# A change to a kernel

A Trainium2 kernel in raw Bass. Each change is traced through the code before it is run; then its result is given, and at the end why.

## The inputs

From the reference program:

~~~python
kernel_name = 'mk_recurrent_d1_jaxref_r2_96d178'
~~~

The reference program's inputs, by name, type and shape:

~~~text
L0_attn_x: float32 [8, 1024, 512]
L0_attn_local_qkv_w: float32 [512, 384]
L0_attn_sparse_qkv_w: float32 [512, 384]
L0_attn_memory_bank: float32 [64, 128]
L0_attn_memory_proj_w: float32 [512, 128]
L0_attn_mem_out_w: float32 [256, 128]
L0_attn_mem_out_b: float32 [128]
L0_attn_pred_in_w: float32 [512, 128]
L0_attn_pred_in_b: float32 [128]
L0_attn_pred1_w: float32 [128, 256]
L0_attn_pred1_b: float32 [256]
L0_attn_pred2_w: float32 [256, 128]
L0_attn_pred2_b: float32 [128]
L0_attn_warboss_w: float32 [512, 512]
L0_attn_warboss_b: float32 [512]
L0_ffn_w1: float32 [512, 2048]
L0_ffn_b1: float32 [2048]
L0_ffn_w2: float32 [2048, 512]
L0_ffn_b2: float32 [512]
~~~

## The kernel

This version passes the check below. Parts that the changes do not touch are left out, as marked.

~~~python
from contextlib import ExitStack
import concourse.bass as bass
from concourse import mybir
F32 = mybir.dt.float32
F32R = mybir.dt.float32r
I32 = mybir.dt.int32
ALU = mybir.AluOpType
ACT = mybir.ActivationFunctionType
AX_X = mybir.AxisListType.X
P = 128
B, S, D = 8, 1024, 512
HD, MEM = 128, 64
WIDTH = 2048
KT = D // P
HALF = 512
TILES = S // P
HTILES = HALF // P
CH = WIDTH // P
TOPK = max(1, int(S * 0.1))
ROUNDS = (TOPK + 7) // 8
SCALE = HD ** -0.5
EPS = 1e-5
LOWEST = -3.0e38
RSQRT_SEED = float(0x5F3759DF)
NEWTON = 4
MP, PI, QL, QS, KL, KS, VL, VS = range(8)
JOBS = ["mp", "pi", "ql", "ms", "p1a", "p1b", "qs", "wt", "kl", "ret", "p2", "ks",
        "tr0", "tr1", "tr2", "tr3", "v01", "v23", "mo"]
NJ = len(JOBS)
BANKS = 8
U_KS, U_KL, U_VL, U_VS = 0, 2, 4, 6
T_QL, T_QS, T_MEM, T_PRED = range(4)
def wait_alone(eng, sem, value, passed):
    eng.wait_ge(sem, value)
    eng.sem_inc(passed, 1)
def product(nc, out, w_hi, w_lo, x_hi, x_lo, first, last):
    nc.tensor.matmul(out, w_hi, x_hi, start=first, stop=False)
    nc.tensor.matmul(out, w_hi, x_lo, start=False, stop=False)
    return nc.tensor.matmul(out, w_lo, x_hi, start=False, stop=last)
def build(nc, x, w, out):
    xnT_d = nc.dram_tensor("xnT_scratch", [2 * B, P, KT, HALF], F32)
    kv_d = nc.dram_tensor("kv_scratch", [B, P, 8, HALF], F32)
    tile_d = nc.dram_tensor("tile_scratch", [B * TILES, P, 4, P], F32)
    with ExitStack() as outer:
        def sb(name, shape, dt):
            return outer.enter_context(nc.sbuf_tensor(name, shape, dt))
# ... lines 47 to 56 left out
def stage1(nc, x, w, xnT_d, kv_d, tile_d, ident, ww_hi, ww_lo, rows_hi, rows_lo, pick, w2, b1):
    XP, PIN, WT, RET = range(4)
    LO = ["xp", "pin", "gelu", "wt", "ret"]
    KV_SLOT = {"ks": 0, "kl": 1}
    LN_STEPS = 4 + 4 * NEWTON
    PER = 2 * NJ
    SM_LOADS = 9
    WQ_LOADS = 8
    with ExitStack() as ctx:
        def sb(name, shape, dt):
            return ctx.enter_context(nc.sbuf_tensor(name, shape, dt))
        def sem(name):
            return ctx.enter_context(nc.semaphore(name))
# ... lines 70 to 106 left out
        ps = ctx.enter_context(nc.psum_tensor("ps1", [P, BANKS, 512], F32))
# ... lines 108 to 133 left out
        def done(n, name):
            return KT + n * NJ + JOBS.index(name) + 1
        def bank(hh, name):
            return (KT + hh * NJ + JOBS.index(name)) % BANKS
# ... lines 138 to 145 left out
        def lo(n, name):
            return n * len(LO) + LO.index(name) + 1
        def first(n):
            return isinstance(n, int) and n == 0
        with nc.Block() as block:
            @block.sync
            def _(sp):
# ... lines 153 to 166 left out
                def steps(b):
                    for hh in range(2):
# ... lines 169 to 171 left out
                        sp.dma_start(xin[:, :, :],
                                     x[bass.ds(nb, 1), nh * HALF:(nh + 1) * HALF, :]
                                     .rearrange("a (t p) d -> p (a t) d", p=P)).then_inc(x_in, 16)
                        sp.wait_ge(bank_read, KT if first(n) else done(n - 1, "tr3"))
                        sp.dma_start(xnT_d[bass.ds(n, 1), :, :, :].rearrange("a p k n -> p (a k) n"),
                                     xnT[:, :, :]).then_inc(xnT_st, 16)
# ... lines 178 to 208 left out
                def column(name):
                    return w[name].rearrange("(p a) -> p a", a=1)
# ... lines 211 to 292 left out
            def _(dve):
                def subtract(out, value, hi):
                    return nc.vector.tensor_tensor(out, value, hi.bitcast(F32), ALU.subtract)
                def layer_norm(n):
                    if not first(n):
                        nc.vector.sem_clear(ln_step)
                    dve.wait_ge(x_in, 16 * (n + 1))
                    step = [0]
                    def link(ins):
                        ins.then_inc(ln_step, 1)
                        step[0] = step[0] + 1
                        dve.wait_ge(ln_step, step[0])
                    for t in range(HTILES):
                        last = nc.vector.bn_stats(stats[:, t, :], xin[:, t, :])
                    link(last)
                    for t in range(HTILES):
                        last = nc.vector.bn_aggr(mv[:, t, :], stats[:, t, :])
                    link(last)
                    link(nc.vector.tensor_scalar(var[:, :], mv[:, :, 1], EPS, None, ALU.add))
                    link(nc.vector.tensor_scalar(rstd[:, :].bitcast(I32), var[:, :].bitcast(I32),
                                                 -0.5, RSQRT_SEED, ALU.mult, ALU.add))
                    for _ in range(NEWTON):
                        link(nc.vector.tensor_tensor(nt[:, :], rstd[:, :], rstd[:, :], ALU.mult))
                        link(nc.vector.tensor_tensor(nt[:, :], nt[:, :], var[:, :], ALU.mult))
                        link(nc.vector.tensor_scalar(nt[:, :], nt[:, :], -0.5, 1.5, ALU.mult, ALU.add))
                        link(nc.vector.tensor_tensor(rstd[:, :], rstd[:, :], nt[:, :], ALU.mult))
                    for t in range(HTILES):
                        last = nc.vector.tensor_scalar(xn[:, t, :], xin[:, t, :], mv[:, t, 0:1],
                                                       rstd[:, t:t + 1], ALU.subtract, ALU.mult)
                    last.then_inc(xn_ready, 1)
                layer_norm(0)
                for k in range(2 * KT):
                    dve.wait_ge(w_in[k], 16 * WQ_LOADS if k < KT else 16)
                    hi, lo_, src = ((wp_hi[:, k, :], wp_lo[:, k, :], wload[:, :]) if k < KT else
                                    (ww_hi[:, k - KT, :], ww_lo[:, k - KT, :], wload[:, 0:D]))
# ... lines 328 to 346 left out
                def steps(b):
                    for hh in range(2):
# ... lines 349 to 359 left out
                        for t in range(HTILES):
                            last = nc.vector.tensor_scalar(we[:, t, :], we[:, t, :], einv[:, t:t + 1], None, ALU.mult)
                        last.then_inc(wn_ready, 1)
                        layer_norm(n + 1)
                        dve.wait_ge(bank_read, done(n, "p1b"))
                        nc.vector.tensor_copy(gelu_hi[:, :, :], gelu[:, :, :]).then_inc(ghi_ready, 1)
                        dve.wait_ge(ghi_ready, n + 1)
                        subtract(gelu_lo[:, :, :], gelu[:, :, :], gelu_hi[:, :, :]).then_inc(lo_ready, 1)
                        dve.wait_ge(bank_read, done(n, "wt"))
                        subtract(act_lo[0:MEM, WT, :], act32[0:MEM, WT % 2, :], act_hi[0:MEM, WT, :]).then_inc(lo_ready, 1)
                        dve.wait_ge(bank_read, done(n, "ret"))
                        subtract(act_lo[:, RET, :], act32[:, RET % 2, :], act_hi[:, RET, :]).then_inc(lo_ready, 1)
                        for k in range(KT):
                            dve.wait_ge(bank_read, done(n, f"tr{k}"))
# ... lines 374 to 383 left out
                def transposes(k, bk):
                    for t in range(HTILES):
                        last = nc.tensor.transpose(ps[:, bk, t * P:(t + 1) * P], xn[:, t, k * P:(k + 1) * P],
                                                   ident[:, :])
                    return last
# ... lines 389 to 457 left out
def stage2(nc, x, w, xnT_d, kv_d, tile_d, ident, ww_hi, ww_lo, rows_hi, rows_lo, pick, w2, b1, out):
    HC = CH // HTILES
    BC = 2 * CH
    GAP = 4
    with ExitStack() as ctx:
        def sb(name, shape, dt):
            return ctx.enter_context(nc.sbuf_tensor(name, shape, dt))
        def sem(name):
            return ctx.enter_context(nc.semaphore(name))
# ... lines 467 to 483 left out
        sc = sb("sc", [P, 2, S], F32)
        work = sb("work", [P, S], F32)
        m8 = sb("m8", [P, 8], F32)
        nms = sb("nms", [P, 2], F32)
# ... lines 488 to 491 left out
        prob = sb("prob", [P, 2, S], F32)
        pT = sb("pT", [P, 2, 512], F32)
# ... lines 494 to 501 left out
        scores = ctx.enter_context(nc.psum_tensor("scores", [P, S], F32))
        hid = ctx.enter_context(nc.psum_tensor("hid", [P, HALF], F32))
        o = ctx.enter_context(nc.psum_tensor("o", [P, D], F32))
        acc = ctx.enter_context(nc.psum_tensor("acc", [P, HTILES, D], F32))
# ... lines 506 to 513 left out
        kv_h, kv_l = sem("kv_h"), sem("kv_l")
        xn_h, xn_l = sem("xn_h"), sem("xn_l")
        tl_h, tl_l = sem("tl_h"), sem("tl_l")
        h_h, h_l = sem("h_h"), sem("h_l")
        pT_h, pT_l = sem("pT_h"), sem("pT_l")
# ... lines 519 to 526 left out
        sc_ready = sem("sc_ready")
        tanh_ready = sem("tanh_ready")
        mix_ready = sem("mix_ready")
        es_ready = sem("es_ready")
# ... lines 531 to 533 left out
        nms_ready = sem("nms_ready")
# ... lines 535 to 543 left out
        STEPS = 2 * ROUNDS - 1
        def known_first(v, least):
            return isinstance(v, int) and v < least
        with nc.Block() as block:
            @block.sync
            def _(sp):
                def load_w1(C, c):
                    if not known_first(C, 2):
                        sp.wait_ge(w1_l, C - 1)
                    sp.dma_start(w1[:, c % 2, :, :], w["w1"].rearrange("(k p) n -> p k n", p=P)
                                 [:, :, (c % CH) * P:(c % CH + 1) * P]).then_inc(w1_in[c % 2], 16)
                def load_kv(g, u, b):
                    if not known_first(g, 2):
                        sp.wait_ge(kv_l, g - 1)
                    sp.dma_start(kv[:, u % 2, :], kv_d[bass.ds(b, 1), :, u, :]
                                 .rearrange("a p n -> p (a n)")).then_inc(kv_in[u % 2], 16)
                def load_xn(g, k, h):
                    if not known_first(g, 2):
                        sp.wait_ge(xn_l, g - 1)
                    sp.dma_start(xnT[:, k % 2, :], xnT_d[bass.ds(h, 1), :, k, :]
                                 .rearrange("a p n -> p (a n)")).then_inc(xn_in[k % 2], 16)
                def load_tl(m, src):
                    if not known_first(m, 1):
                        wait_alone(sp, tl_l, m, sp_passed)
                    sp.dma_start(tl[:, :, :], tile_d[bass.ds(src, 1), :, :, :]
                                 .rearrange("a p s n -> p (a s) n")).then_inc(tl_in, 16)
# ... lines 570 to 580 left out
                def load_x(m, b, T):
                    if not known_first(m, 2):
                        wait_alone(sp, fin_ready, m - 1, sp_passed)
                    sp.dma_start(xin[:, T % 2, :], x[bass.ds(b, 1), T * P:(T + 1) * P, :]
                                 .rearrange("a p n -> p (a n)")).then_inc(xr_in[T % 2], 16)
                def store(m, b, T):
                    wait_alone(sp, fin_ready, m + 1, sp_passed)
                    sp.dma_start(out[bass.ds(b, 1), T * P:(T + 1) * P, :].rearrange("a p n -> p (a n)"),
                                 gate[:, T % HTILES, :]).then_inc(out_st[T % HTILES], 16)
                def slots(b):
                    nb = (b + 1) & (B - 1)
                    for T in range(TILES):
                        m, C, t = b * TILES + T, b * BC + T * HC, T % HTILES
                        pb, pT = (b, 0) if T >= HTILES else (b - 1, HTILES)
                        pm = m - t - HTILES
                        some = not known_first(m, HTILES)
                        load_w1(C + 4, T * HC + 4)
                        load_tl(m + 1, m + 1 if T < TILES - 1 else nb * TILES)
                        if t == 1 and some:
                            store(pm + 3, pb, pT + 3)
                        if t == 2:
                            load_x(m - 2, b, T - 2)
                            load_x(m - 1, b, T - 1)
                        if T == 0:
                            load_kv(8 * b + GAP, U_VL, b)
                            load_kv(8 * b + GAP + 1, U_VL + 1, b)
                        if T == 1:
                            load_kv(8 * b + GAP + 2, U_VS, b)
                            load_kv(8 * b + GAP + 3, U_VS + 1, b)
                        if T == TILES - 1:
                            load_kv(8 * b + GAP + 4, U_KS, nb)
                            load_kv(8 * b + GAP + 5, U_KS + 1, nb)
                        if t == HTILES - 1:
                            hh = T // HTILES
                            g = KT * (2 * b + hh + 1)
                            nh = 2 * b + 1 if hh == 0 else 2 * nb
                            load_xn(g, 0, nh)
                            load_xn(g + 1, 1, nh)
                        if t == 0 and some:
                            load_x(pm + 2, pb, pT + 2)
                            store(pm, pb, pT)
                        load_w1(C + 5, T * HC + 5)
                        if t == 0 and some:
                            load_x(pm + 3, pb, pT + 3)
                            store(pm + 1, pb, pT + 1)
                        load_w1(C + 6, T * HC + 6)
                        if T == TILES - 1:
                            load_kv(8 * b + GAP + 6, U_KL, nb)
                            load_kv(8 * b + GAP + 7, U_KL + 1, nb)
                        if t == 0 and some:
                            store(pm + 2, pb, pT + 2)
                        load_w1(C + 7, T * HC + 7)
                        if t == HTILES - 1:
                            load_xn(g + 2, 2, nh)
                            load_xn(g + 3, 3, nh)
                slots(0)
                with sp.Fori(1, B) as b:
                    slots(b)
                for T in range(HTILES, TILES):
# ... lines 640 to 649 left out
            def _(act):
                def hi(out_, src, ready):
                    return nc.scalar.activation(out_, src, ACT.Copy).then_inc(ready, 1)
                def split_w1(C, c):
                    act.wait_ge(w1_in[c % 2], 8 * (C - c % 2) + 16)
                    hi(w1_hi[:, c % 2, :, :], w1[:, c % 2, :, :], w1_h)
                def split_kv(g, u):
                    act.wait_ge(kv_in[u % 2], 8 * (g - u % 2) + 16)
                    hi(kv_hi[:, u, :], kv[:, u % 2, :], kv_h)
                def split_xn(g, k):
                    act.wait_ge(xn_in[k % 2], 8 * (g - k % 2) + 16)
                    hi(xnT_hi[:, k, :], xnT[:, k % 2, :], xn_h)
                def split_tl(m, parity):
                    act.wait_ge(tl_in, 16 * m + 16)
                    hi(tl_hi[:, parity, :, :], tl[:, :, :], tl_h)
                def sparse_scores(m, parity):
                    act.wait_ge(ss_done, m + 1)
                    if not known_first(m, 2):
                        act.wait_ge(masked, m - 1)
                    nc.scalar.activation(sc[:, parity, :], scores[:, :], ACT.Copy, scale=SCALE).then_inc(sc_ready, 1)
                def chunk(C, c):
                    act.wait_ge(f1_done, C + 1)
                    if not known_first(C, 2):
                        act.wait_ge(h_l, C - 1)
                        act.wait_ge(f2_done, C - 1)
                    bias = b1[:, c % CH:c % CH + 1]
                    nc.scalar.activation(h32[:, c % 2, :], hid[:, :], ACT.Relu, bias=bias)
                    nc.scalar.activation(h_hi[:, c % 2, :], hid[:, :], ACT.Relu, bias=bias).then_inc(h_h, 1)
                    hi(w2_hi[:, c % 2, :], w2[:, c % CH, :], w2_h)
                    split_w1(C + 2, c + 2)
                def transposed(i):
                    act.wait_ge(tr_done, i + 1)
                    for j in range(2):
                        if not known_first(i, 1):
                            act.wait_ge(pT_l, 2 * i - 1 + j)
                        c = slice(j * 512, (j + 1) * 512)
                        nc.scalar.activation(pT[:, j, :], scores[:, c], ACT.Copy)
                        nc.scalar.activation(pT_hi[:, c], scores[:, c], ACT.Copy).then_inc(pT_h, 1)
                def head_out(i, head):
                    act.wait_ge(pv_done, i + 1)
                    nc.scalar.activation(at[:, head, :], o[:, 0:P], ACT.Copy)
                    nc.scalar.activation(at_hi[:, head, :], o[:, 0:P], ACT.Copy).then_inc(at_h, 1)
                def gates(h):
                    act.wait_ge(f2_done, CH * (h + 1))
                    for t in range(HTILES):
                        if not known_first(h, 1):
                            act.wait_ge(out_st[t], 16 * h)
                        nc.scalar.activation(gate[:, t, :], acc[:, t, :], ACT.Tanh, scale=0.5).then_inc(tanh_ready, 1)
                def mix(m, t):
                    act.wait_ge(mix_done, m + 1)
                    if not known_first(m, HTILES):
                        act.wait_ge(prod_ready, m - HTILES + 1)
                    nc.scalar.activation(mixed[:, t, :], o[:, :], ACT.Copy, scale=0.5).then_inc(mix_ready, 1)
                split_tl(0, 0)
                split_kv(0, U_KS)
                split_kv(1, U_KS + 1)
                split_w1(0, 0)
                split_w1(1, 1)
                sparse_scores(0, 0)
                for k in range(KT):
                    split_xn(k, k)
                split_kv(2, U_KL)
                split_kv(3, U_KL + 1)
                def sparse_end(m):
                    act.wait_ge(invs_ready, m + 1)
                    nc.scalar.activation(prob[:, 1, :], prob[:, 1, :], ACT.Copy, scale=inv[:, 1:2]).then_inc(pr_ready, 1)
                    transposed(2 * m + 1)
                def slots(b):
                    for T in range(TILES):
                        m, C, c = b * TILES + T, b * BC + T * HC, T * HC
                        h = 2 * b + T // HTILES
                        if T % HTILES == 0 and not known_first(m, 1):
                            gates(h - 1)
                        chunk(C, c)
                        if T == 1:
                            split_kv(8 * b + GAP + 2, U_VS)
                            split_kv(8 * b + GAP + 3, U_VS + 1)
                        if not known_first(m, 1):
                            sparse_end(m - 1)
                        chunk(C + 1, c + 1)
                        if T == 0:
                            split_kv(8 * b + GAP, U_VL)
                            split_kv(8 * b + GAP + 1, U_VL + 1)
                        if T == TILES - 1:
                            split_kv(8 * b + GAP + 4, U_KS)
                            split_kv(8 * b + GAP + 5, U_KS + 1)
                        if not known_first(m, 1):
                            head_out(2 * m - 1, 1)
                        act.wait_ge(nms_ready, m + 1)
                        nc.scalar.activation(prob[:, 1, :], sc[:, T % 2, :], ACT.Exp, bias=nms[:, T % 2:T % 2 + 1])\
                            .then_inc(es_ready, 1)
                        if not known_first(m, 1):
                            mix(m - 1, (T - 1) % HTILES)
                        chunk(C + 2, c + 2)
                        split_tl(m + 1, (T + 1) % 2)
                        act.wait_ge(nml_ready, m + 1)
                        nc.scalar.activation(prob[:, 0, :], scores[:, :], ACT.Exp, bias=nml[:, :], scale=SCALE,
                                             accum_out=sums[:, 0:1]).then_inc(el_ready, 1)
                        act.wait_ge(invl_ready, m + 1)
                        nc.scalar.activation(prob[:, 0, :], prob[:, 0, :], ACT.Copy, scale=inv[:, 0:1])\
                            .then_inc(pr_ready, 1)
                        chunk(C + 3, c + 3)
                        if T % HTILES == HTILES - 1:
                            for k in range(2):
                                split_xn(KT * (h + 1) + k, k)
                        transposed(2 * m)
                        sparse_scores(m + 1, (T + 1) % 2)
                        if T % HTILES == HTILES - 1:
                            for k in range(2, KT):
                                split_xn(KT * (h + 1) + k, k)
                        if T == TILES - 1:
                            split_kv(8 * b + GAP + 6, U_KL)
                            split_kv(8 * b + GAP + 7, U_KL + 1)
                        head_out(2 * m, 0)
                slots(0)
                with act.Fori(1, B) as b:
                    slots(b)
                gates(2 * B - 1)
                sparse_end(B * TILES - 1)
                head_out(2 * B * TILES - 1, 1)
                mix(B * TILES - 1, HTILES - 1)
            @block.gpsimd
            def _(pool):
                def lo(out_, value, hi_, ready):
                    return nc.gpsimd.tensor_tensor(out_, value, hi_.bitcast(F32), ALU.subtract).then_inc(ready, 1)
                def split_w1(C, c):
                    pool.wait_ge(w1_h, C + 1)
                    lo(w1_lo[:, c % 2, :, :], w1[:, c % 2, :, :], w1_hi[:, c % 2, :, :], w1_l)
                def split_kv(g, u):
                    pool.wait_ge(kv_h, g + 1)
                    lo(kv_lo[:, u, :], kv[:, u % 2, :], kv_hi[:, u, :], kv_l)
                def split_xn(g, k):
                    pool.wait_ge(xn_h, g + 1)
                    lo(xnT_lo[:, k, :], xnT[:, k % 2, :], xnT_hi[:, k, :], xn_l)
                def split_tl(m, parity):
                    pool.wait_ge(tl_h, m + 1)
                    lo(tl_lo[:, parity, :, :], tl[:, :, :], tl_hi[:, parity, :, :], tl_l)
                def chunk(C, c):
                    pool.wait_ge(h_h, C + 1)
                    lo(h_lo[:, c % 2, :], h32[:, c % 2, :], h_hi[:, c % 2, :], h_l)
                    pool.wait_ge(w2_h, C + 1)
                    lo(w2_lo[:, c % 2, :], w2[:, c % CH, :], w2_hi[:, c % 2, :], w2_l)
                    split_w1(C + 2, c + 2)
                def transposed(i):
                    for j in range(2):
                        pool.wait_ge(pT_h, 2 * i + j + 1)
                        lo(pT_lo[:, j * 512:(j + 1) * 512], pT[:, j, :], pT_hi[:, j * 512:(j + 1) * 512], pT_l)
                def head_out(i, head):
                    pool.wait_ge(at_h, i + 1)
                    lo(at_lo[:, head, :], at[:, head, :], at_hi[:, head, :], at_l)
                def residual(m, T):
                    t = T % HTILES
                    pool.wait_ge(gate_ready, m + 1)
                    pool.wait_ge(mix_ready, m + 1)
                    nc.gpsimd.tensor_tensor(gate[:, t, :], gate[:, t, :], mixed[:, t, :], ALU.mult)\
                        .then_inc(prod_ready, 1)
                    pool.wait_ge(prod_ready, m + 1)
                    pool.wait_ge(xr_in[T % 2], 8 * (m - T % 2) + 16)
                    nc.gpsimd.tensor_tensor(gate[:, t, :], gate[:, t, :], xin[:, T % 2, :], ALU.add)\
                        .then_inc(fin_ready, 1)
# ... lines 810 to 816 left out
                split_kv(2, U_KL)
                split_kv(3, U_KL + 1)
                def slots(b):
                    for T in range(TILES):
                        m, C, c = b * TILES + T, b * BC + T * HC, T * HC
                        h, t = 2 * b + T // HTILES, T % HTILES
                        finish = t == 0 and not known_first(m, HTILES)
                        pm, pT = m - HTILES, (T - HTILES) % TILES
                        chunk(C, c)
                        if T == 1:
                            split_kv(8 * b + GAP + 2, U_VS)
                            split_kv(8 * b + GAP + 3, U_VS + 1)
                        if not known_first(m, 1):
                            transposed(2 * m - 1)
                        if finish:
                            residual(pm, pT)
                        chunk(C + 1, c + 1)
                        if finish:
                            residual(pm + 1, pT + 1)
                        if T == 0:
                            split_kv(8 * b + GAP, U_VL)
                            split_kv(8 * b + GAP + 1, U_VL + 1)
                        if T == TILES - 1:
                            split_kv(8 * b + GAP + 4, U_KS)
                            split_kv(8 * b + GAP + 5, U_KS + 1)
                        if not known_first(m, 1):
                            head_out(2 * m - 1, 1)
                        chunk(C + 2, c + 2)
                        split_tl(m + 1, (T + 1) % 2)
                        if finish:
                            residual(pm + 2, pT + 2)
                        chunk(C + 3, c + 3)
                        if finish:
                            residual(pm + 3, pT + 3)
                        if T % HTILES == HTILES - 1:
                            for k in range(2):
                                split_xn(KT * (h + 1) + k, k)
                        transposed(2 * m)
                        if T % HTILES == HTILES - 1:
                            for k in range(2, KT):
                                split_xn(KT * (h + 1) + k, k)
                        if T == TILES - 1:
                            split_kv(8 * b + GAP + 6, U_KL)
                            split_kv(8 * b + GAP + 7, U_KL + 1)
                        head_out(2 * m, 0)
                slots(0)
                with pool.Fori(1, B) as b:
                    slots(b)
                transposed(2 * B * TILES - 1)
                head_out(2 * B * TILES - 1, 1)
                for T in range(HTILES, TILES):
                    residual((B - 1) * TILES + T, T)
            @block.vector
            def _(dve):
                def apply_threshold(m, parity):
                    dve.wait_ge(es_ready, m + 1)
                    nc.vector.scalar_tensor_tensor(out=prob[:, 1, :], in0=sc[:, parity, :],
                                                   scalar=m8[:, (TOPK - 1) % 8:(TOPK - 1) % 8 + 1],
# ... lines 875 to 878 left out
                def gates(h):
                    for t in range(HTILES):
                        dve.wait_ge(tanh_ready, HTILES * h + t + 1)
                        nc.vector.scalar_tensor_tensor(out=gate[:, t, :], in0=gate[:, t, :], scalar=1.0,
                                                       in1=acc[:, t, :], op0=ALU.add, op1=ALU.mult)\
                            .then_inc(gate_ready, 1)
                def full_max(m):
                    dve.wait_ge(sl_done, m + 1)
                    nc.vector.tensor_reduce(mxl[:, :], scores[:, :], AX_X, ALU.max).then_inc(nml_step, 1)
                    dve.wait_ge(nml_step, m + 1)
                    nc.vector.tensor_scalar(nml[:, :], mxl[:, :], -SCALE, None, ALU.mult).then_inc(nml_ready, 1)
                def full_inverse(m):
                    dve.wait_ge(el_ready, m + 1)
                    nc.vector.reciprocal(inv[:, 0:1], sums[:, 0:1]).then_inc(invl_ready, 1)
                def search(m, T, b):
                    done = 1 + STEPS * T
                    dve.wait_ge(step, done)
                    wait_alone(dve, sc_ready, m + 1, dve_passed)
                    for r in range(ROUNDS):
                        src = sc[:, T % 2, :] if r == 0 else work[:, :]
                        nc.vector.max(m8[:, :], src).then_inc(step, 1)
                        dve.wait_ge(step, done + 2 * r + 1)
                        if r == 0:
                            nc.vector.tensor_scalar(nms[:, T % 2:T % 2 + 1], m8[:, 0:1], -1.0, None, ALU.mult)\
                                .then_inc(nms_ready, 1)
                        if r < ROUNDS - 1:
                            nc.vector.match_replace(work[:, :], m8[:, :], src, LOWEST).then_inc(step, 1)
                            dve.wait_ge(step, done + 2 * r + 2)
                        if r == 1 and T % HTILES == 0 and not known_first(m, 1):
                            gates(2 * b + T // HTILES - 1)
                        if r == 7:
                            full_max(m)
                        if r == 8:
                            full_inverse(m)
                def slots(b):
                    for T in range(TILES):
                        m = b * TILES + T
                        if not known_first(m, 1):
                            apply_threshold(m - 1, (T - 1) % 2)
                        if T == 0:
                            if not known_first(m, 1):
                                nc.vector.sem_clear(step)
                            nc.vector.memset(m8[:, :], LOWEST).then_inc(step, 1)
                        search(m, T, b)
# ... lines 923 to 926 left out
                gates(2 * B - 1)
            @block.tensor
            def _(pe):
                def f1(C, c):
                    pe.wait_ge(w1_l, C + 1)
                    if not known_first(C, 1):
                        pe.wait_ge(h_h, C)
                    for k in range(KT):
                        last = product(nc, hid[:, :], w1_hi[:, c % 2, k, :], w1_lo[:, c % 2, k, :],
                                       xnT_hi[:, k, :], xnT_lo[:, k, :], k == 0, k == KT - 1)
                    last.then_inc(f1_done, 1)
                def f2(C, c, h):
                    pe.wait_ge(h_l, C + 1)
                    pe.wait_ge(w2_l, C + 1)
                    start = c % CH == 0
                    if start and not known_first(C, 1):
                        pe.wait_ge(gate_ready, HTILES * h)
                    for t in range(HTILES):
                        last = product(nc, acc[:, t, :], h_hi[:, c % 2, t * P:(t + 1) * P],
                                       h_lo[:, c % 2, t * P:(t + 1) * P], w2_hi[:, c % 2, :], w2_lo[:, c % 2, :],
                                       start, False)
                        if c % CH == CH - 1:
                            nc.tensor.matmul(acc[:, t, :], pick[:, 1, :], rows_hi[:, :], start=False, stop=False)
                            last = nc.tensor.matmul(acc[:, t, :], pick[:, 1, :], rows_lo[:, :], start=False, stop=True)
                    last.then_inc(f2_done, 1)
                def head_scores(parity, slot, unit, done):
                    for j in range(2):
                        last = product(nc, scores[:, j * 512:(j + 1) * 512], tl_hi[:, parity, slot, :],
                                       tl_lo[:, parity, slot, :], kv_hi[:, unit + j, :], kv_lo[:, unit + j, :],
                                       True, True)
                    last.then_inc(done, 1)
                def transposes(i, head):
                    pe.wait_ge(pr_ready, i + 1)
                    for j in range(TILES):
                        last = nc.tensor.transpose(scores[:, j * P:(j + 1) * P], prob[:, head, j * P:(j + 1) * P],
                                                   ident[:, :])
                    last.then_inc(tr_done, 1)
                def head_out(i, unit):
                    pe.wait_ge(pT_l, 2 * i + 2)
                    for j in range(TILES):
                        u, c = unit + j // HTILES, slice((j % HTILES) * P, (j % HTILES + 1) * P)
                        last = product(nc, o[:, 0:P], kv_hi[:, u, c], kv_lo[:, u, c], pT_hi[:, j * P:(j + 1) * P],
                                       pT_lo[:, j * P:(j + 1) * P], j == 0, j == TILES - 1)
                    last.then_inc(pv_done, 1)
                def sparse_head_out(m, b_kv):
                    pe.wait_ge(at_h, 2 * m + 1)
                    pe.wait_ge(kv_l, b_kv)
                    head_out(2 * m + 1, U_VS)
                def mix(m, parity):
                    pe.wait_ge(at_l, 2 * m + 2)
                    for j in range(2):
                        product(nc, o[:, :], at_hi[:, j, :], at_lo[:, j, :], ww_hi[:, j, :], ww_lo[:, j, :],
                                j == 0, False)
                    for j in (T_MEM, T_PRED):
                        product(nc, o[:, :], tl_hi[:, parity, j, :], tl_lo[:, parity, j, :], ww_hi[:, j, :],
                                ww_lo[:, j, :], False, False)
                    nc.tensor.matmul(o[:, :], pick[:, 0, :], rows_hi[:, :], start=False, stop=False)
                    nc.tensor.matmul(o[:, :], pick[:, 0, :], rows_lo[:, :], start=False, stop=True)\
                        .then_inc(mix_done, 1)
                def sparse_scores(m, parity, kv_count):
                    pe.wait_ge(tl_l, m + 1)
                    if kv_count is not None:
                        pe.wait_ge(kv_l, kv_count)
                    head_scores(parity, T_QS, U_KS, ss_done)
                sparse_scores(0, 0, 2)
                def slots(b):
                    for T in range(TILES):
                        m, C, c = b * TILES + T, b * BC + T * HC, T * HC
                        h, t = 2 * b + T // HTILES, T % HTILES
                        if t == 0:
                            pe.wait_ge(xn_l, KT * (h + 1))
                        f1(C, c)
                        pe.wait_ge(sc_ready, m + 1)
                        if not known_first(m, 1):
                            transposes(2 * m - 1, 1)
                        if t > 0:
                            f2(C - 1, c - 1, h)
                        f1(C + 1, c + 1)
                        if not known_first(m, 1):
                            sparse_head_out(m - 1, 8 * b + GAP + (4 if T > 0 else 0))
                        f2(C, c, h)
                        if not known_first(m, 1):
                            mix(m - 1, (T + 1) % 2)
                            pe.wait_ge(pT_h, 4 * m)
                        if T == 0:
                            pe.wait_ge(kv_l, 8 * b + GAP)
                        head_scores(T % 2, T_QL, U_KL, sl_done)
                        f1(C + 2, c + 2)
                        f2(C + 1, c + 1, h)
                        f1(C + 3, c + 3)
                        transposes(2 * m, 0)
                        f2(C + 2, c + 2, h)
                        pe.wait_ge(pT_h, 4 * m + 2)
                        sparse_scores(m + 1, (T + 1) % 2, 8 * b + GAP + 6 if T == TILES - 1 else None)
                        if not known_first(m, 1):
                            pe.wait_ge(mix_ready, m)
                        if T == 0:
                            pe.wait_ge(kv_l, 8 * b + GAP + 2)
                        head_out(2 * m, U_VL)
                        if t == HTILES - 1:
                            f2(C + 3, c + 3, h)
                slots(0)
                with pe.Fori(1, B) as b:
                    slots(b)
                m = B * TILES - 1
                pe.wait_ge(sc_ready, m + 2)
                transposes(2 * m + 1, 1)
                sparse_head_out(m, 8 * B + GAP)
                mix(m, m % 2)
def program(nc, ins, out):
    names = {n.removeprefix("L0_attn_").removeprefix("L0_ffn_"): a for n, a in ins.items()}
    build(nc, names["x"], names, out)
_OUT = ((B, S, D), "float32")
_ORDER = ["L0_attn_x", "L0_attn_local_qkv_w", "L0_attn_sparse_qkv_w", "L0_attn_memory_bank",
# ... lines 1041 to 1043 left out
def kernel(**inputs):
# ... lines 1045 to 1050 left out
    for name in _ORDER:
        a = _np.ascontiguousarray(inputs[name])
        arrays[f"in_{name}"] = a
        args[name] = nc.dram_tensor(f"in_{name}", a.shape, _mybir.dt.from_np(a.dtype), kind="ExternalInput").ap()
    shape, dtype = _OUT
    out = nc.dram_tensor("out_0", shape, _mybir.dt.from_np(_np.dtype(dtype)), kind="ExternalOutput").ap()
# ... lines 1057 to 1060 left out
~~~

## The check

Each version is built for the chip and then run in the instruction-level simulator with its race detector on. The run must end, and the outputs must be finite and agree with the reference within bounds. A version can fail by a data race, a semaphore race, a deadlock, NaN or inf, wrong values, a read of memory that it has not written, or a refusal by the build. The simulator fills memory that was never written with NaN and refuses most reads of bytes that still belong to an earlier tile.

## Change 1, to the kernel above

~~~diff
--- before.py
+++ after.py
@@ -360,13 +360,13 @@
                         for t in range(HTILES):
                             last = nc.vector.tensor_scalar(we[:, t, :], we[:, t, :], einv[:, t:t + 1], None, ALU.mult)
                         last.then_inc(wn_ready, 1)
-                        layer_norm(n + 1)
                         dve.wait_ge(bank_read, done(n, "p1b"))
                         nc.vector.tensor_copy(gelu_hi[:, :, :], gelu[:, :, :]).then_inc(ghi_ready, 1)
                         dve.wait_ge(ghi_ready, n + 1)
                         subtract(gelu_lo[:, :, :], gelu[:, :, :], gelu_hi[:, :, :]).then_inc(lo_ready, 1)
                         dve.wait_ge(bank_read, done(n, "wt"))
                         subtract(act_lo[0:MEM, WT, :], act32[0:MEM, WT % 2, :], act_hi[0:MEM, WT, :]).then_inc(lo_ready, 1)
+                        layer_norm(n + 1)
                         dve.wait_ge(bank_read, done(n, "ret"))
                         subtract(act_lo[:, RET, :], act32[:, RET % 2, :], act_hi[:, RET, :]).then_inc(lo_ready, 1)
                         for k in range(KT):
@@ -596,8 +596,6 @@
                         some = not known_first(m, HTILES)
                         load_w1(C + 4, T * HC + 4)
                         load_tl(m + 1, m + 1 if T < TILES - 1 else nb * TILES)
-                        if t == 1 and some:
-                            store(pm + 3, pb, pT + 3)
                         if t == 2:
                             load_x(m - 2, b, T - 2)
                             load_x(m - 1, b, T - 1)
@@ -623,6 +621,8 @@
                         if t == 0 and some:
                             load_x(pm + 3, pb, pT + 3)
                             store(pm + 1, pb, pT + 1)
+                        if t == 2 and some:
+                            store(pm + 3, pb, pT + 3)
                         load_w1(C + 6, T * HC + 6)
                         if T == TILES - 1:
                             load_kv(8 * b + GAP + 6, U_KL, nb)
@@ -667,7 +667,7 @@
                     if not known_first(m, 2):
                         act.wait_ge(masked, m - 1)
                     nc.scalar.activation(sc[:, parity, :], scores[:, :], ACT.Copy, scale=SCALE).then_inc(sc_ready, 1)
-                def chunk(C, c):
+                def chunk(C, c, h_next):
                     act.wait_ge(f1_done, C + 1)
                     if not known_first(C, 2):
                         act.wait_ge(h_l, C - 1)
@@ -676,6 +676,9 @@
                     nc.scalar.activation(h32[:, c % 2, :], hid[:, :], ACT.Relu, bias=bias)
                     nc.scalar.activation(h_hi[:, c % 2, :], hid[:, :], ACT.Relu, bias=bias).then_inc(h_h, 1)
                     hi(w2_hi[:, c % 2, :], w2[:, c % CH, :], w2_h)
+                    if c % CH == CH - 1:
+                        for k in range(KT):
+                            split_xn(KT * h_next + k, k)
                     split_w1(C + 2, c + 2)
                 def transposed(i):
                     act.wait_ge(tr_done, i + 1)
@@ -705,7 +708,6 @@
                 split_kv(1, U_KS + 1)
                 split_w1(0, 0)
                 split_w1(1, 1)
-                sparse_scores(0, 0)
                 for k in range(KT):
                     split_xn(k, k)
                 split_kv(2, U_KL)
@@ -718,52 +720,49 @@
                     for T in range(TILES):
                         m, C, c = b * TILES + T, b * BC + T * HC, T * HC
                         h = 2 * b + T // HTILES
-                        if T % HTILES == 0 and not known_first(m, 1):
+                        some = not known_first(m, 1)
+                        sparse_scores(m, T % 2)
+                        if T % HTILES == 0 and some:
                             gates(h - 1)
-                        chunk(C, c)
+                        chunk(C, c, h + 1)
+                        if some:
+                            head_out(2 * m - 2, 0)
                         if T == 1:
                             split_kv(8 * b + GAP + 2, U_VS)
                             split_kv(8 * b + GAP + 3, U_VS + 1)
-                        if not known_first(m, 1):
+                        if T == TILES - 1:
+                            split_kv(8 * b + GAP + 4, U_KS)
+                            split_kv(8 * b + GAP + 5, U_KS + 1)
+                        if some:
                             sparse_end(m - 1)
-                        chunk(C + 1, c + 1)
+                        chunk(C + 1, c + 1, h + 1)
+                        act.wait_ge(nms_ready, m + 1)
+                        nc.scalar.activation(prob[:, 1, :], sc[:, T % 2, :], ACT.Exp, bias=nms[:, T % 2:T % 2 + 1])\
+                            .then_inc(es_ready, 1)
                         if T == 0:
                             split_kv(8 * b + GAP, U_VL)
                             split_kv(8 * b + GAP + 1, U_VL + 1)
-                        if T == TILES - 1:
-                            split_kv(8 * b + GAP + 4, U_KS)
-                            split_kv(8 * b + GAP + 5, U_KS + 1)
-                        if not known_first(m, 1):
+                        if some:
                             head_out(2 * m - 1, 1)
-                        act.wait_ge(nms_ready, m + 1)
-                        nc.scalar.activation(prob[:, 1, :], sc[:, T % 2, :], ACT.Exp, bias=nms[:, T % 2:T % 2 + 1])\
-                            .then_inc(es_ready, 1)
-                        if not known_first(m, 1):
-                            mix(m - 1, (T - 1) % HTILES)
-                        chunk(C + 2, c + 2)
-                        split_tl(m + 1, (T + 1) % 2)
                         act.wait_ge(nml_ready, m + 1)
                         nc.scalar.activation(prob[:, 0, :], scores[:, :], ACT.Exp, bias=nml[:, :], scale=SCALE,
                                              accum_out=sums[:, 0:1]).then_inc(el_ready, 1)
                         act.wait_ge(invl_ready, m + 1)
                         nc.scalar.activation(prob[:, 0, :], prob[:, 0, :], ACT.Copy, scale=inv[:, 0:1])\
                             .then_inc(pr_ready, 1)
-                        chunk(C + 3, c + 3)
-                        if T % HTILES == HTILES - 1:
-                            for k in range(2):
-                                split_xn(KT * (h + 1) + k, k)
-                        transposed(2 * m)
-                        sparse_scores(m + 1, (T + 1) % 2)
-                        if T % HTILES == HTILES - 1:
-                            for k in range(2, KT):
-                                split_xn(KT * (h + 1) + k, k)
+                        chunk(C + 2, c + 2, h + 1)
                         if T == TILES - 1:
                             split_kv(8 * b + GAP + 6, U_KL)
                             split_kv(8 * b + GAP + 7, U_KL + 1)
-                        head_out(2 * m, 0)
+                        if some:
+                            mix(m - 1, (T - 1) % HTILES)
+                        split_tl(m + 1, (T + 1) % 2)
+                        transposed(2 * m)
+                        chunk(C + 3, c + 3, h + 1)
                 slots(0)
                 with act.Fori(1, B) as b:
                     slots(b)
+                head_out(2 * B * TILES - 2, 0)
                 gates(2 * B - 1)
                 sparse_end(B * TILES - 1)
                 head_out(2 * B * TILES - 1, 1)
@@ -784,11 +783,14 @@
                 def split_tl(m, parity):
                     pool.wait_ge(tl_h, m + 1)
                     lo(tl_lo[:, parity, :, :], tl[:, :, :], tl_hi[:, parity, :, :], tl_l)
-                def chunk(C, c):
+                def chunk(C, c, h_next):
                     pool.wait_ge(h_h, C + 1)
                     lo(h_lo[:, c % 2, :], h32[:, c % 2, :], h_hi[:, c % 2, :], h_l)
                     pool.wait_ge(w2_h, C + 1)
                     lo(w2_lo[:, c % 2, :], w2[:, c % CH, :], w2_hi[:, c % 2, :], w2_l)
+                    if c % CH == CH - 1:
+                        for k in range(KT):
+                            split_xn(KT * h_next + k, k)
                     split_w1(C + 2, c + 2)
                 def transposed(i):
                     for j in range(2):
@@ -820,48 +822,45 @@
                     for T in range(TILES):
                         m, C, c = b * TILES + T, b * BC + T * HC, T * HC
                         h, t = 2 * b + T // HTILES, T % HTILES
+                        some = not known_first(m, 1)
                         finish = t == 0 and not known_first(m, HTILES)
                         pm, pT = m - HTILES, (T - HTILES) % TILES
-                        chunk(C, c)
+                        chunk(C, c, h + 1)
+                        if some:
+                            head_out(2 * m - 2, 0)
                         if T == 1:
                             split_kv(8 * b + GAP + 2, U_VS)
                             split_kv(8 * b + GAP + 3, U_VS + 1)
-                        if not known_first(m, 1):
-                            transposed(2 * m - 1)
+                        if T == TILES - 1:
+                            split_kv(8 * b + GAP + 4, U_KS)
+                            split_kv(8 * b + GAP + 5, U_KS + 1)
                         if finish:
                             residual(pm, pT)
-                        chunk(C + 1, c + 1)
-                        if finish:
-                            residual(pm + 1, pT + 1)
+                        if some:
+                            transposed(2 * m - 1)
+                        chunk(C + 1, c + 1, h + 1)
                         if T == 0:
                             split_kv(8 * b + GAP, U_VL)
                             split_kv(8 * b + GAP + 1, U_VL + 1)
-                        if T == TILES - 1:
-                            split_kv(8 * b + GAP + 4, U_KS)
-                            split_kv(8 * b + GAP + 5, U_KS + 1)
-                        if not known_first(m, 1):
+                        if finish:
+                            residual(pm + 1, pT + 1)
+                        if some:
                             head_out(2 * m - 1, 1)
-                        chunk(C + 2, c + 2)
-                        split_tl(m + 1, (T + 1) % 2)
-                        if finish:
-                            residual(pm + 2, pT + 2)
-                        chunk(C + 3, c + 3)
-                        if finish:
-                            residual(pm + 3, pT + 3)
-                        if T % HTILES == HTILES - 1:
-                            for k in range(2):
-                                split_xn(KT * (h + 1) + k, k)
-                        transposed(2 * m)
-                        if T % HTILES == HTILES - 1:
-                            for k in range(2, KT):
-                                split_xn(KT * (h + 1) + k, k)
+                        chunk(C + 2, c + 2, h + 1)
                         if T == TILES - 1:
                             split_kv(8 * b + GAP + 6, U_KL)
                             split_kv(8 * b + GAP + 7, U_KL + 1)
-                        head_out(2 * m, 0)
+                        if finish:
+                            residual(pm + 2, pT + 2)
+                        if t == 1 and not known_first(m, HTILES):
+                            residual(m - 2, (T - 2) % TILES)
+                        split_tl(m + 1, (T + 1) % 2)
+                        transposed(2 * m)
+                        chunk(C + 3, c + 3, h + 1)
                 slots(0)
                 with pool.Fori(1, B) as b:
                     slots(b)
+                head_out(2 * B * TILES - 2, 0)
                 transposed(2 * B * TILES - 1)
                 head_out(2 * B * TILES - 1, 1)
                 for T in range(HTILES, TILES):
@@ -906,9 +905,9 @@
                             dve.wait_ge(step, done + 2 * r + 2)
                         if r == 1 and T % HTILES == 0 and not known_first(m, 1):
                             gates(2 * b + T // HTILES - 1)
+                        if r == 6:
+                            full_max(m)
                         if r == 7:
-                            full_max(m)
-                        if r == 8:
                             full_inverse(m)
                 def slots(b):
                     for T in range(TILES):
@@ -927,11 +926,13 @@
                 gates(2 * B - 1)
             @block.tensor
             def _(pe):
-                def f1(C, c):
+                def f1(C, c, h):
                     pe.wait_ge(w1_l, C + 1)
                     if not known_first(C, 1):
                         pe.wait_ge(h_h, C)
                     for k in range(KT):
+                        if c % CH == 0:
+                            pe.wait_ge(xn_l, KT * h + k + 1)
                         last = product(nc, hid[:, :], w1_hi[:, c % 2, k, :], w1_lo[:, c % 2, k, :],
                                        xnT_hi[:, k, :], xnT_lo[:, k, :], k == 0, k == KT - 1)
                     last.then_inc(f1_done, 1)
@@ -988,48 +989,49 @@
                     if kv_count is not None:
                         pe.wait_ge(kv_l, kv_count)
                     head_scores(parity, T_QS, U_KS, ss_done)
-                sparse_scores(0, 0, 2)
                 def slots(b):
                     for T in range(TILES):
                         m, C, c = b * TILES + T, b * BC + T * HC, T * HC
                         h, t = 2 * b + T // HTILES, T % HTILES
-                        if t == 0:
-                            pe.wait_ge(xn_l, KT * (h + 1))
-                        f1(C, c)
-                        pe.wait_ge(sc_ready, m + 1)
-                        if not known_first(m, 1):
-                            transposes(2 * m - 1, 1)
+                        some = not known_first(m, 1)
+                        if some:
+                            pe.wait_ge(pT_h, 4 * m - 2)
+                        sparse_scores(m, T % 2, 8 * b + 2 if T == 0 else None)
+                        f1(C, c, h)
+                        if some:
+                            if not known_first(m, 2):
+                                pe.wait_ge(mix_ready, m - 1)
+                            head_out(2 * m - 2, U_VL)
                         if t > 0:
                             f2(C - 1, c - 1, h)
-                        f1(C + 1, c + 1)
-                        if not known_first(m, 1):
-                            sparse_head_out(m - 1, 8 * b + GAP + (4 if T > 0 else 0))
-                        f2(C, c, h)
-                        if not known_first(m, 1):
-                            mix(m - 1, (T + 1) % 2)
+                        pe.wait_ge(sc_ready, m + 1)
+                        if some:
+                            transposes(2 * m - 1, 1)
+                        f1(C + 1, c + 1, h)
+                        if some:
                             pe.wait_ge(pT_h, 4 * m)
                         if T == 0:
                             pe.wait_ge(kv_l, 8 * b + GAP)
                         head_scores(T % 2, T_QL, U_KL, sl_done)
-                        f1(C + 2, c + 2)
+                        f2(C, c, h)
+                        if some:
+                            sparse_head_out(m - 1, 8 * b + GAP + (4 if T > 0 else 0))
+                        f1(C + 2, c + 2, h)
                         f2(C + 1, c + 1, h)
-                        f1(C + 3, c + 3)
+                        if some:
+                            mix(m - 1, (T + 1) % 2)
                         transposes(2 * m, 0)
+                        f1(C + 3, c + 3, h)
                         f2(C + 2, c + 2, h)
-                        pe.wait_ge(pT_h, 4 * m + 2)
-                        sparse_scores(m + 1, (T + 1) % 2, 8 * b + GAP + 6 if T == TILES - 1 else None)
-                        if not known_first(m, 1):
-                            pe.wait_ge(mix_ready, m)
-                        if T == 0:
-                            pe.wait_ge(kv_l, 8 * b + GAP + 2)
-                        head_out(2 * m, U_VL)
                         if t == HTILES - 1:
                             f2(C + 3, c + 3, h)
                 slots(0)
                 with pe.Fori(1, B) as b:
                     slots(b)
                 m = B * TILES - 1
-                pe.wait_ge(sc_ready, m + 2)
+                pe.wait_ge(mix_ready, m)
+                head_out(2 * m, U_VL)
+                pe.wait_ge(pT_h, 4 * m + 2)
                 transposes(2 * m + 1, 1)
                 sparse_head_out(m, 8 * B + GAP)
                 mix(m, m % 2)
~~~

### Trace

1. Hunks in order.
 - Stage 1 vector: `layer_norm(n + 1)` moves below the `wt` subtract (xn, ln_step, xn_ready).
 - Sync: `store(pm + 3, ...)` moves from t == 1 to t == 2, after `load_w1(C + 5, ...)` (gate, out_st).
 - Scalar `chunk`: gains `h_next` and four `split_xn` before `split_w1(C + 2, c + 2)` when `c % CH == CH - 1`. The slot order is redone: sparse_scores first, head_out(2m-2, 0) one slot later, mix later.
 - GpSimd `chunk`: same insertion, same reordering; residual(pm+3) moves to t == 1.
 - Vector: full_max at r == 6, full_inverse at r == 7.
 - Tensor: `f1` takes h and waits on xn_l per k. sparse_scores(m) opens the slot, head_out(2m-2) follows f1(C), and several waits are removed or replaced.

2. Stage 1: can PE starve of xn, or is xn overwritten early? Within the printed tail of each step, the vector engine waits `done(n, f"tr{k}")` for all k before the next step, so later placement only widens the gap after the old reads. The norm still precedes the vector waits on the tr jobs. The order of lo_ready increments is unchanged: gelu, wt, ret. The PE job body is left out, so the exact consumer wait is not visible. Nothing printed contradicts the move.

3. The moved store. At t == 2, pm+3 = m-3, and the store waits for fin_ready m-2. GpSimd runs `residual(m - 2, (T - 2) % TILES)` at t == 1; that is the same tile (base+1-2 = base-1), with T = 5 giving 3 and T = 1 giving 7. Its mix(base-1) is issued by ScalarE in slot t = 0, earlier. `load_x(m - 1, b, T - 1)` at t == 2 waits fin_ready m-2, which that residual meets. The gate buffer is next rewritten by gates, which waits `out_st[t]`. This place is ordered.

4. The scores banks, at m = 1. PE waits pT_h 4·1-2 = 2 (both copies of transposed(0)), then runs sparse_scores(1). It waits sc_ready 2 before transposes(1), then pT_h 4 before head_scores. transposes(2) waits pr_ready 3, which follows the Exp read. Each rewrite of scores follows a wait on its reader.

5. The o bank, at m = 1. head_out(0) starts with no mix yet. sparse_head_out(0) waits at_h 1, after ScalarE copied the first result. mix(0) waits at_l 2. At m = 2, `pe.wait_ge(mix_ready, m - 1)` is 1, so mix(0) was copied out. Ordered.

6. A removed wait: `pe.wait_ge(kv_l, 8 * b + GAP + 2)` before head_out on U_VL. At m = 1 head_out(0) waits pT_l 2. GpSimd issues split_kv of U_VL (T == 0, after chunk C+1) before transposed(0), and sparse_scores(1) also waits tl_l 2, incremented later still. The Trainium skill's GPSIMD page warns that consecutive Pool instructions are not a barrier between the Q7 cores, but a semaphore increment follows completion on all eight cores, and each core serves its partitions in order. A later instruction completed on every core therefore implies the earlier one is complete. That closes the order for these 128-partition operations.

7. New waits in f1: `pe.wait_ge(xn_l, KT * h + k + 1)`. At h = 0 these are 1..4, the prologue splits. At h = 1 they are 5..8, which need split_xn(4..7). Those splits now sit inside chunk 15. Who feeds them?

8. Run T = 3, b = 0: C = 12, h = 0, g = KT·(2·0+0+1) = 4. CH = 16, so c = 15 triggers in `chunk(C + 3, c + 3, h + 1)`. There ScalarE runs split_xn(4,0), (5,1), (6,2), (7,3), then `split_w1(C + 2, c + 2)`, which is split 17. GpSimd's chunk has the same order.

9. split_xn(6, 2) on ScalarE executes `act.wait_ge(xn_in[k % 2], 8 * (g - k % 2) + 16)` = xn_in[0] ≥ 8·6+16 = 64. Each load adds 16 to xn_in[0]. Loads with even index are 0, 2, 4, 6, so 64 needs the load of index 6. Loads 0, 2 and 4 give only 48.

10. Load 6 is `load_xn(g + 2, 2, nh)` on the sync queue. In slot T = 3 it stands in the last `if t == HTILES - 1:` block, directly after `load_w1(C + 7, T * HC + 7)`; no hunk moves it. load_w1(19) starts with `sp.wait_ge(w1_l, C - 1)`, that is w1_l ≥ 18.

11. What makes w1_l 18? split_w1 is the incrementing step, one per index, and chunk X contains split X+2. Count 18 means indices 0..17 are done. Split 17 belongs to chunk 15. After chunk 14 the count is 17, short by one. Does the prologue give an extra one? ScalarE's prologue splits 0 and 1 only. GpSimd's prologue is partly left out, but each of its splits waits `w1_h, C + 1`, and w1_h comes only from ScalarE's splits, so w1_l cannot run ahead of w1_h.

12. Does ScalarE reach split 17 before the blocked wait? No: `split_w1` is the last line of `chunk`, after the four split_xn. The cycle is:
 - ScalarE, in chunk 15, waits xn_in[0] ≥ 64, which needs load_xn(6).
 - Sync, at load_w1(19), waits w1_l ≥ 18 before issuing load_xn(6).
 - GpSimd, in chunk 15, cannot do split 17: it is at split_xn(6), waiting xn_h ≥ 7, and w1_h ≥ 18 also needs ScalarE's split 17.

13. Could load_xn(6) be issued earlier by another call? In slots() load_xn appears only in the t == 3 blocks; the first pair, `load_xn(g, 0, nh)` and `load_xn(g + 1, 1, nh)`, covers 4 and 5. A sync prologue is left out, but the old text consumed the same indices in the same slot with `8 * (g - k % 2) + 16`. An extra prologue load of index 6 would also need xn_l ≥ 5, which split 4 in chunk 15 alone supplies. The old text avoided the cycle because split_xn of k = 2, 3 followed the whole of chunk C+3, split 17 included.

14. Remaining places, briefly. The vector rounds r == 6 and r == 7 keep full_max before full_inverse, and ScalarE's Exp lies between them through nml_ready and el_ready. The PE h_h and f1_done chain is unchanged in count. The four new scalar splits rewrite xnT_hi after `f1_done, C + 1` for chunk 15, so PE has finished reading. No earlier stop appears for m = 0..2, where c = 15 does not occur.

15. Weighing. The cycle at T = 3 of the first batch does not depend on timing: three queues each wait on a line behind another's wait. No race found precedes it. The forecast is a deadlock between sync, ScalarE and GpSimd at the first half boundary of stage 2.

Verdict before the run: it deadlocks (chance of passing: 3 in 100).

### Result

The version deadlocked.

~~~text
DeadlockException: Deadlock detected!
simulate(): machine quiescent with 27 timeline(s) still parked — deadlock:
  core 0 I-2113: parked on SemWait { wait: SyncWait { sync_type: semaphore, id: 148, ant_name: Some("w1_l"), wait_mode: sem_ge_imm, wait_value: Some(18), wait_reg: None }, receive_overhead_ns: 0 }
  core 0 I-2943: parked on SemWait { wait: SyncWait { sync_type: semaphore, id: 138, ant_name: Some("xn_in0"), wait_mode: sem_ge_imm, wait_value: Some(64), wait_reg: None }, receive_overhead_ns: 8 }
  core 0 I-4425: parked on SemWait { wait: SyncWait { sync_type: semaphore, id: 153, ant_name: Some("xn_h"), wait_mode: sem_ge_imm, wait_value: Some(7), wait_reg: None }, receive_overhead_ns: 35 }
[cut]
~~~

## Trying a fix

Steps 9 to 12 hold: sync waits w1_l 18 in load_w1(19), ScalarE xn_in0 64 in split_xn(6), GpSimd xn_h 7. Load 6 must be issued ahead of load_w1(19); moving both loads on sync keeps the early splits.

~~~diff
--- before.py
+++ after.py
@@ -630,8 +630,8 @@
                         if t == 0 and some:
                             store(pm + 2, pb, pT + 2)
-                        load_w1(C + 7, T * HC + 7)
                         if t == HTILES - 1:
                             load_xn(g + 2, 2, nh)
                             load_xn(g + 3, 3, nh)
+                        load_w1(C + 7, T * HC + 7)
                 slots(0)
                 with sp.Fori(1, B) as b:
~~~

Loads 6 and 7 wait only for xn_l 5 and 6, which splits 4 and 5 in chunk 15 supply. Splits 6, 7 and 17 can follow, and w1_l 18 releases load_w1(19), first needed in chunk 17. All semaphore counts and buffers stay the same. At T = 7 the kv loads still precede this block. The main risk is a hidden fault in later slots, such as the moved store or the left-out epilogue; the printed waits there appear consistent. Chance of passing: 87 in 100.

The patched version passed the check.

The run confirms that the order of the sync queue was the fault; the patched version was not run on a chip. The patch cures the cycle and keeps every move of change 1. Where t == 3, load 19 and its like now stand behind the `xn_l` waits of both `load_xn` calls. Those waits hold back nothing that `w1_l` would have released: `w1_l` 18 comes from split 17, which GpSimd issues after splits 4 to 7. Putting `split_w1` before the `split_xn` loop in both `chunk` functions would also break the cycle, but would undo part of the change.

## Why change 1 failed

The deciding rule comes from the code: each queue issues in order, so a load behind an unmet wait never starts. Before the change the same load order was safe, because the `split_xn` calls for the next half followed the whole of `chunk(C + 3, c + 3)`.

A chip would hang too (not run): the Trainium skill's hang page names unsatisfiable semaphore waits as a cause, and its DMA page puts the wait on the issuing sequencer.

The trace in hindsight. Steps 8 to 12 decided it, and their counts hold when recounted.

Step 6 has a slip: `tl_l` 2 "incremented later still". GpSimd's `split_tl(m + 1, (T + 1) % 2)` stands before `transposed(2 * m)`, though after the U_VL splits, so the order it closes still holds.

Steps 2, 11 and 13 touched left-out lines. The message settles 11 and 13: no hidden prologue supplied load 6 or an eighteenth split. Step 2's doubt about stage 1 is not settled by the deadlock itself; the patched version keeps that move and passed.

To carry over. When a consumer is moved ahead of another step on its engine, check whether the load feeding it is queued behind a wait that only that other step can meet. Compare the two orders with the counts at the first boundary where both occur.
